# A change to a kernel

A Trainium2 kernel in raw Bass. Each change is traced through the code before it is run; then its result is given, and at the end why.

## The inputs

From the reference program:

~~~python
kernel_name = 'mk_xattn_ffn_d2_seqx_r4_553c8e'
~~~

The reference program's inputs, by name, type and shape:

~~~text
x: float32 [4, 512, 512]
ctx_2048: float32 [4, 512, 512]
mask_Bx1xS2_ff0: float32 [4, 1, 512]
L0_ffn_gate_w: float32 [64, 512]
L0_ffn_w_gate: float32 [64, 512, 352]
L0_ffn_w_up: float32 [64, 512, 352]
L0_ffn_w_down: float32 [64, 352, 512]
L0_ffn_sw_gate: float32 [512, 704]
L0_ffn_sw_up: float32 [512, 704]
L0_ffn_sw_down: float32 [704, 512]
L1_xattn_Wh: float32 [4, 128, 128]
L1_xattn_wg_w: float32 [512, 512]
L1_xattn_wo_w: float32 [512, 512]
L1_xattn_gn_gamma: float32 [512]
L1_xattn_gn_beta: float32 [512]
L1_ffn_router_w: float32 [16, 512]
L1_ffn_e_bias: float32 [16]
L1_ffn_gate_up_proj: float32 [16, 384, 512]
L1_ffn_down_proj: float32 [16, 512, 192]
L1_ffn_shared_gate_w: float32 [192, 512]
L1_ffn_shared_up_w: float32 [192, 512]
L1_ffn_shared_down_w: float32 [512, 192]
~~~

## The kernel

This version passes the check below. Parts that the changes do not touch are left out, as marked.

~~~python
import numpy as np
import concourse.bass as bass
from concourse import mybir
from contextlib import ExitStack
F32 = mybir.dt.float32
BF16 = mybir.dt.bfloat16
I32 = mybir.dt.int32
U32 = mybir.dt.uint32
ALU = mybir.AluOpType
ACT = mybir.ActivationFunctionType
AX = mybir.AxisListType
P = 128
B = 4
S = 512
D = 512
T = B * S
NT = T // P
KC = D // P
TB = S // P
# ... lines 20 to 28 left out
NH, HD = 4, 128
N_TILES0 = E0 * CAP // P
N_TILES1 = T * K1 // P + E1
AHEAD = 2
UNIT = 2 * P
UNITS = T // UNIT
# ... lines 35 to 40 left out
def chunks(width):
    return [(c, min(P, width - c)) for c in range(0, width, P)]
class Chain:
    def __init__(self, eng, sem):
        self.eng, self.sem, self.n = eng, sem, 0
    def __call__(self, ins):
        ins.then_inc(self.sem, 1)
        self.n += 1
        self.eng.wait_ge(self.sem, self.n)
class Program:
    def __init__(self, nc, dram, ctx):
        self.nc, self.dram, self.ctx, self.sems = nc, dram, ctx, []
        self.bank = [ctx.enter_context(nc.psum_tensor(f"bank{i}", [P, 512], F32)) for i in range(8)]
        self.x = self.sb(ctx, "x_res", [P, NT, D])
        self.xnT = None
        self.const = self.sb(ctx, "const", [P, C_ALL])
        self.up = self.sb(ctx, "up", [P, P], BF16)
        self.ones = self.sb(ctx, "ones", [P, P], BF16)
        self.tile_expert = self.sb(ctx, "tile_expert", [P, N_TILES1], I32)
        self.tile_begin = self.sb(ctx, "tile_begin", [P, N_TILES1], I32)
        self.ident = self.const[:, C_ID:C_ID + P]
    def sb(self, ctx, name, shape, dt=F32):
        return ctx.enter_context(self.nc.sbuf_tensor(name, shape, dt))
    def hold_xnT(self, ctx, name):
        self.xnT = self.sb(ctx, name, [P, KC, T])
    def sem(self, name):
        self.sems.append(self.nc.alloc_semaphore(name=name))
        return self.sems[-1]
    def clear_semaphores(self):
        self.nc.clear_and_free_semaphores(self.sems)
        self.nc.all_engine_barrier()
        self.sems = []
def rsqrt_steps(nc, link, out, var, sd, tmp):
    link(nc.vector.reciprocal(out, sd))
    link(nc.vector.tensor_tensor(tmp, out, out, ALU.mult))
    link(nc.vector.tensor_tensor(tmp, tmp, var, ALU.mult))
    link(nc.vector.tensor_scalar(tmp, tmp, -0.5, 1.5, ALU.mult, ALU.add))
    link(nc.vector.tensor_tensor(out, out, tmp, ALU.mult))
def cross_attention(pg):
    nc, x, bank = pg.nc, pg.x, pg.bank
    with ExitStack() as ctx:
        def sb(name, shape, dt=F32):
            return pg.sb(ctx, "xa_" + name, shape, dt)
        c = sb("context", [P, NT, S])
        xh = sb("normed", [P, NT, D])
        mask = sb("mask", [P, B, S])
        qx = sb("qx", [P, 2, TB, D], BF16)
        qc = sb("qc", [P, NT, S], BF16)
        qxT = sb("qxT", [P, 2, KC, P], BF16)
        t = sb("t", [P, 2, TB * D])
# ... lines 91 to 96 stand in the diff
        sd = sb("sd", [P, NT])
        rs = sb("rs", [P, NT])
        tmp = sb("tmp", [P, NT])
        am = sb("am", [P, 2, B])
        amp = sb("amp", [P, 2])
        amax = sb("amax", [P, 2])
        scale = sb("scale", [P, 2])
        undo = sb("undo", [P, 2])
        both = sb("both", [P, 1])
        const_in = pg.sem("xa_const_in")
# ... lines 107 to 112 stand in the diff
        normed = pg.sem("xa_normed")
        masked = pg.sem("xa_masked")
        row_max = pg.sem("xa_row_max")
        all_max = pg.sem("xa_all_max")
        scale_ready = pg.sem("xa_scale_ready")
        scaled = pg.sem("xa_scaled")
        quantised = pg.sem("xa_quantised")
        quantised_b = pg.sem("xa_quantised_b")
# ... lines 121 to 126 stand in the diff
        copied = pg.sem("xa_copied")
        product = pg.sem("xa_product")
        added = pg.sem("xa_added")
        listed = pg.sem("xa_listed")
        zeroed = pg.sem("xa_zeroed")
        zeros = sb("zeros", [P, D])
        bankb = [bank[i][:, :].bitcast(BF16)[:, 0:KC * P].rearrange("p (k t) -> p k t", k=KC) for i in (0, 1)]
        with nc.Block() as block:
            @block.sync
            def _(sp):
                sp.dma_start(pg.const[:], pg.dram["const"]).then_inc(const_in, 16)
                for b in range(B):
                    sp.dma_start(x[:, TB * b:TB * b + TB, :],
                                 pg.dram["x"][b].rearrange("(n p) d -> p n d", p=P)).then_inc(x_in[b], 16)
                for b in range(B):
                    sp.dma_start(c[:, TB * b:TB * b + TB, :],
                                 pg.dram["context"][b].rearrange("(n p) d -> p n d", p=P)).then_inc(c_in[b], 16)
# ... lines 144 to 149 stand in the diff
                sp.wait_ge(listed, 32 + 16 * NT)
            @block.gpsimd
            def _(pool):
                nc.gpsimd.memset(zeros[:], 0.0).then_inc(zeroed, 1)
                pool.wait_ge(row_max, 1)
                nc.gpsimd.partition_all_reduce(amax[:], amp[:], P, bass.bass_isa.ReduceOp.max).then_inc(all_max, 1)
                pool.wait_ge(mask_in, 16)
                pool.wait_ge(normed, NT)
                for b in range(B):
                    for i, dst in ((2 * b, flat(qc, b)), (2 * b + 1, qx[:, b % 2].rearrange("p n d -> p (n d)"))):
                        pool.wait_ge(lifted, i + 1)
                        if i % 2 and b >= 2:
                            pool.wait_ge(turned, TB * (b - 1))
                        nc.gpsimd.tensor_tensor(dst[:, HALF:], t[:, i % 2, HALF:], m[:, i % 2, HALF:],
                                                ALU.subtract).then_inc(lowered, 1)
                        pool.wait_ge(lowered, i + 1)
                        nc.gpsimd.tensor_scalar(dst[:, HALF:], dst[:, HALF:], FP8_MAX, -FP8_MAX, ALU.min,
                                                ALU.max).then_inc(quantised_b, 1)
                    for n in range(TB * b, TB * b + TB):
                        nc.gpsimd.tensor_tensor(x[:, n, :], x[:, n, :], mask[:, n // TB, :], ALU.add).then_inc(masked, 1)
            @block.scalar
            def _(act):
                def copies(b):
                    for n in range(TB * b, TB * b + TB):
                        act.wait_ge(turned, n + 1)
                        if n >= 2:
                            act.wait_ge(product, n - 1)
                        nc.scalar.copy(qxT[:, n % 2], bankb[n % 2]).then_inc(copied, 1)
                for b in range(B):
# ... lines 179 to 190 stand in the diff
                    multiply_scale(2 * b, c[:, four, :].rearrange("p n d -> p (n d)"), scale[:, 1:2])
# ... lines 192 to 197 stand in the diff
                link = Chain(v, dve)
                v.wait_ge(const_in, 16)
                nc.vector.tensor_copy(pg.up[:], pg.const[:, C_UP:C_UP + P])
                nc.vector.memset(pg.ones[:], 1.0)
                link(nc.vector.tensor_copy(identb[:], pg.ident))
                for b in range(B):
                    tiles = range(TB * b, TB * b + TB)
                    four = slice(TB * b, TB * b + TB)
                    v.wait_ge(x_in[b], 16)
                    for n in tiles:
                        last = nc.vector.bn_stats(stats[:, n, :], x[:, n, :])
                    link(last)
                    for n in tiles:
                        last = nc.vector.bn_aggr(mv[:, n, :], stats[:, n, :])
                    link(last)
                    link(nc.vector.tensor_scalar(var[:, four], mv[:, four, 1], LN_EPS, None, ALU.add))
                    nc.vector.tensor_copy(tmp[:, four], var[:, four]).then_inc(var_ready, 1)
                    v.wait_ge(sd_ready, b + 1)
                    rsqrt_steps(nc, link, rs[:, four], var[:, four], sd[:, four], tmp[:, four])
                    for n in tiles:
                        nc.vector.tensor_scalar(xh[:, n, :], x[:, n, :], mv[:, n, 0:1], rs[:, n:n + 1],
                                                ALU.subtract, ALU.mult).then_inc(normed, 1)
                    v.wait_ge(normed, TB * b + TB)
                    nc.vector.tensor_reduce(am[:, 0, b:b + 1], xh[:, four, :], AX.XY, ALU.max,
                                            apply_absolute_value=True)
                for b in range(B):
                    v.wait_ge(c_in[b], 16)
                    last = nc.vector.tensor_reduce(am[:, 1, b:b + 1], c[:, TB * b:TB * b + TB, :], AX.XY, ALU.max,
                                                   apply_absolute_value=True)
                link(last)
                nc.vector.tensor_reduce(amp[:], am[:], AX.X, ALU.max).then_inc(row_max, 1)
                v.wait_ge(all_max, 1)
                link(nc.vector.tensor_scalar(undo[:], amax[:], 1e-12, None, ALU.max))
                link(nc.vector.reciprocal(scale[:], undo[:]))
                link(nc.vector.tensor_scalar(scale[:], scale[:], FP8_MAX, None, ALU.mult))
                link(nc.vector.reciprocal(undo[:], scale[:]))
                link(nc.vector.tensor_tensor(both[:], undo[:, 0:1], undo[:, 1:2], ALU.mult))
                nc.vector.tensor_copy(tmp[:, 0:1], both[:]).then_inc(scale_ready, 1)
                def quantise(i, dst):
                    v.wait_ge(scaled, i + 1)
                    if i >= 2:
                        v.wait_ge(quantised_b, i - 1)
                    bits = tb[:, i % 2, :].bitcast(mybir.dt.uint16)
                    link(nc.vector.tensor_scalar(m[:, i % 2].bitcast(mybir.dt.uint16), bits, EXPONENT_BITS, None,
                                                 ALU.bitwise_and))
                    link(nc.vector.tensor_scalar(m[:, i % 2], m[:, i % 2], MIN_NORMAL, SNAP, ALU.max, ALU.mult))
                    nc.vector.tensor_tensor(t[:, i % 2, :], t[:, i % 2, :], m[:, i % 2], ALU.add).then_inc(lifted, 1)
                    v.wait_ge(lifted, i + 1)
                    link(nc.vector.tensor_tensor(dst[:, 0:HALF], t[:, i % 2, 0:HALF], m[:, i % 2, 0:HALF],
                                                 ALU.subtract))
                    nc.vector.tensor_scalar(dst[:, 0:HALF], dst[:, 0:HALF], FP8_MAX, -FP8_MAX, ALU.min,
                                            ALU.max).then_inc(quantised, 1)
                def add(n):
                    v.wait_ge(product, n + 1)
                    v.wait_ge(masked, n + 1)
                    nc.vector.scalar_tensor_tensor(out=x[:, n, :], in0=bank[2 + n % 2][:], scalar=both[:, 0:1],
                                                   in1=x[:, n, :], op0=ALU.mult, op1=ALU.add).then_inc(added, 1)
                for b in range(B):
                    four = slice(TB * b, TB * b + TB)
                    quantise(2 * b, qc[:, four, :].rearrange("p n d -> p (n d)"))
                    if b >= 2:
                        v.wait_ge(turned, TB * (b - 1))
                    quantise(2 * b + 1, qx[:, b % 2].rearrange("p n d -> p (n d)"))
                    if b >= 1:
                        for n in range(TB * b - TB, TB * b):
                            add(n)
                for n in range(NT - TB, NT):
# ... lines 265 to 270 stand in the diff
                        pe.wait_ge(quantised_b, n // TB * 2 + 2)
                    if n >= 2:
                        pe.wait_ge(copied, n - 1)
                    for k in range(KC):
                        last = nc.tensor.transpose(bankb[n % 2][:, k, :], qx[:, n // TB % 2, n % TB, k * P:(k + 1) * P],
                                                   identb[:])
                    last.then_inc(turned, 1)
                def multiply(n):
                    pe.wait_ge(copied, n + 1)
                    if n >= 2:
                        pe.wait_ge(added, n - 1)
                    for k in range(KC):
# ... lines 283 to 291 stand in the diff
                multiply(NT - 1)
def layernorm(pg, name, rows=None, routed=None, preload=None):
    nc, x, bank = pg.nc, pg.x, pg.bank
    with ExitStack() as ctx:
        xh = pg.sb(ctx, name + "_normed", [P, 4, D])
        y = pg.sb(ctx, name + "_routed", [P, 2, TB, D]) if routed is not None else None
        stats = pg.sb(ctx, name + "_stats", [P, TB, 6])
        mv = pg.sb(ctx, name + "_mv", [P, NT, 2])
        var = pg.sb(ctx, name + "_var", [P, NT])
        sd = pg.sb(ctx, name + "_sd", [P, NT])
        rs = pg.sb(ctx, name + "_rs", [P, NT])
        tmp = pg.sb(ctx, name + "_tmp", [P, NT])
        dve = pg.sem(name + "_dve")
        fetched = [pg.sem(f"{name}_fetched{b}") for b in range(B)]
        summed = pg.sem(name + "_summed")
        var_ready = pg.sem(name + "_var_ready")
        sd_ready = pg.sem(name + "_sd_ready")
        normed = pg.sem(name + "_normed")
        turned = pg.sem(name + "_turned")
        copied = pg.sem(name + "_copied")
        stored = [pg.sem(f"{name}_stored{i}") for i in range(4)]
        with nc.Block() as block:
            if routed is not None:
                @block.gpsimd
                def _(pool):
                    for n in range(NT):
                        b = n // TB
                        pool.wait_ge(fetched[b], 16)
                        nc.gpsimd.tensor_tensor(x[:, n, :], x[:, n, :], y[:, b % 2, n % TB, :], ALU.add
                                                ).then_inc(summed, 1)
            @block.vector
            def _(v):
                link = Chain(v, dve)
                for b in range(B):
                    four = slice(TB * b, TB * b + TB)
                    for n in range(TB):
                        if routed is not None:
                            v.wait_ge(summed, TB * b + n + 1)
                        last = nc.vector.bn_stats(stats[:, n, :], x[:, TB * b + n, :])
                    link(last)
                    for n in range(TB):
                        last = nc.vector.bn_aggr(mv[:, TB * b + n, :], stats[:, n, :])
                    link(last)
                    link(nc.vector.tensor_scalar(var[:, four], mv[:, four, 1], LN_EPS, None, ALU.add))
                    nc.vector.tensor_copy(tmp[:, four], var[:, four]).then_inc(var_ready, 1)
                    v.wait_ge(sd_ready, b + 1)
                    rsqrt_steps(nc, link, rs[:, four], var[:, four], sd[:, four], tmp[:, four])
                    for n in range(TB * b, TB * b + TB):
                        if n >= 4:
                            v.wait_ge(turned, n - 3)
# ... lines 342 to 346 left out
            def _(act):
                for b in range(B):
# ... lines 349 to 351 left out
                    for n in range(TB * b, TB * b + TB):
                        act.wait_ge(turned, n + 1)
                        nc.scalar.copy(pg.xnT[:, :, n * P:(n + 1) * P],
# ... lines 355 to 366 left out
            def _(sp):
                if routed is not None:
                    for b in range(B):
                        if b >= 2:
                            sp.wait_ge(summed, TB * (b - 1))
                        sp.dma_start(y[:, b % 2], routed[b * S:(b + 1) * S, :].rearrange("(n p) d -> p n d", p=P)
# ... lines 373 to 381 left out
class Shared:
    def __init__(self, pg, ctx, layer):
        self.pg, self.nc, self.layer = pg, pg.nc, layer
# ... lines 385 to 402 left out
    def tensor(self, pe, u, piece, xT, xT_in, arrived):
        nc, bank, n = self.nc, self.pg.bank, self.n
        if piece < n:
# ... lines 406 to 408 left out
            elif c == 1:
# ... lines 410 to 435 left out
        nc, bank, x = self.nc, self.pg.bank, self.pg.x
# ... lines 437 to 448 left out
def route0(pg, experts, shared):
    nc, x, bank, dram = pg.nc, pg.x, pg.bank, pg.dram
    E, K = E0, K0
    KEPT = UNITS0 * UNIT // P
    with ExitStack() as ctx:
        def sb(n, shape, dt=F32):
            return pg.sb(ctx, "r0_" + n, shape, dt)
        xnT = sb("xnT", [P, KC, (KEPT + TB) * P])
# ... lines 457 to 469 left out
        at = sb("at", [P, TB, 8])
# ... lines 471 to 475 left out
        before = sb("before", [P, TB + 1, E], BF16)
# ... lines 477 to 500 left out
        with nc.Block() as block:
            @block.sync
            def _(sp):
                sp.dma_start(router[:], dram["router0"]).then_inc(router_in, 16)
                shared.load(sp)
                for b in range(B):
# ... lines 507 to 509 left out
                    for n in range(TB * b, TB * b + TB, 2):
                        if n >= KEPT:
                            sp.wait_ge(copied, n + 2)
                            sp.dma_start(dram["turned_rows"][n // 2], xnT[:, :, column(n):column(n) + UNIT]
# ... lines 514 to 532 left out
            def _(pe):
# ... lines 534 to 541 left out
                def choose(n):
                    pe.wait_ge(copied, n + 1)
                    at = half(n // TB).start + n % TB * E
                    for k in range(KC):
                        last = nc.tensor.matmul(bank[2][:, at:at + E], xnT[:, k, column(n):column(n) + P],
# ... lines 547 to 565 left out
                def piece(g):
                    u = g // STEP
                    shared.tensor(pe, u, g % STEP, xnT[:, :, u * UNIT:(u + 1) * UNIT], copied, 2 * u + 2)
# ... lines 569 to 578 left out
            def _(act):
# ... lines 580 to 583 left out
                def copies(b):
                    for n in range(TB * b, TB * b + TB):
# ... lines 586 to 588 left out
                        nc.scalar.copy(xnT[:, :, column(n):column(n) + P],
                                       bank[n % 2][:].rearrange("p (k t) -> p k t", k=KC)).then_inc(copied, 1)
                    act.wait_ge(routed, b + 1)
                    nc.scalar.copy(logits[:, b % 2], bank[2][:, half(b)].rearrange("p (n e) -> p n e", e=E)
# ... lines 593 to 611 left out
            def _(v):
# ... lines 613 to 634 left out
                def rank(b):
# ... lines 636 to 644 left out
                    link(nc.vector.tensor_copy(at[:], top_at[:]))
                def choose():
                    for n in range(TB):
                        last = nc.vector.tensor_tensor(chosen[:, n], at[:, n, 0:K].unsqueeze(2).to_broadcast([P, K, E]),
# ... lines 649 to 731 left out
def route1(pg, shared):
    nc, x, bank, dram = pg.nc, pg.x, pg.bank, pg.dram
    E, K = E1, K1
    PIECES = shared.n + 2
    with ExitStack() as ctx:
        def sb(n, shape, dt=F32):
            return pg.sb(ctx, "r1_" + n, shape, dt)
        xnT = sb("xnT", [P, KC, T])
# ... lines 740 to 752 left out
        at = sb("at", [P, TB, 8])
# ... lines 754 to 759 left out
        before = sb("before", [P, TB + 1, E], BF16)
# ... lines 761 to 766 left out
        after = sb("after", [P, N_TILES1, E])
# ... lines 768 to 785 left out
        with nc.Block() as block:
# ... lines 787 to 806 left out
            def _(pool):
                for n in range(NT):
                    if n % TB == 0:
                        pool.wait_ge(slots_ready, n // TB + 1)
                    for k in range(K):
                        nc.gpsimd.indirect_dma_start(
                            out=dram["list1"], out_offset=bass.IndirectOffsetOnAxis(ap=slots[:, n, k:k + 1], axis=0),
                            in_=entries[:, n, k, :], in_offset=None, bounds_check=E * T - 1,
# ... lines 815 to 817 left out
            def _(pe):
# ... lines 819 to 826 left out
                def choose(n):
                    pe.wait_ge(copied, n + 1)
                    at = half(n // TB).start + n % TB * E
                    for k in range(KC):
                        last = nc.tensor.matmul(bank[2][:, at:at + E], xnT[:, k, n * P:(n + 1) * P],
# ... lines 832 to 850 left out
                def piece(g):
                    u = g // PIECES
                    shared.tensor(pe, u, g % PIECES, xnT[:, :, u * UNIT:(u + 1) * UNIT], copied, 2 * u + 2)
# ... lines 854 to 866 left out
            def _(act):
# ... lines 868 to 871 left out
                def copies(b):
                    for n in range(TB * b, TB * b + TB):
                        act.wait_ge(turned, n + 1)
                        nc.scalar.copy(xnT[:, :, n * P:(n + 1) * P],
# ... lines 876 to 893 left out
            def _(v):
# ... lines 895 to 916 left out
                def rank(b):
# ... lines 918 to 928 left out
                    link(nc.vector.tensor_copy(at[:], top_at[:]))
                def choose():
                    for n in range(TB):
                        last = nc.vector.tensor_tensor(chosen[:, n], at[:, n, 0:K].unsqueeze(2).to_broadcast([P, K, E]),
# ... lines 933 to 960 left out
                def find_slots(b):
# ... lines 962 to 971 left out
                    link(nc.vector.scalar_tensor_tensor(out=slot[:], in0=at[:, :, 0:K], scalar=float(T), in1=slot[:],
                                                        op0=ALU.mult, op1=ALU.add))
                    nc.vector.tensor_copy(slots[:, TB * b:TB * b + TB, :], slot[:]).then_inc(slots_ready, 1)
                def place_tiles():
# ... lines 976 to 995 left out
                    link(nc.vector.scalar_tensor_tensor(out=begin[:], in0=te[:], scalar=float(T), in1=begin[:],
                                                        op0=ALU.mult, op1=ALU.add))
                    link(nc.vector.tensor_scalar(begin[:], begin[:], float(E * T), None, ALU.min))
# ... lines 999 to 1033 left out
        self.nc, self.dram = pg.nc, pg.dram
# ... lines 1035 to 1049 left out
def experts_and_shared0(pg, weights, shared):
    nc, bank, dram = pg.nc, pg.bank, pg.dram
# ... lines 1052 to 1055 left out
    with ExitStack() as ctx:
        def sb(n, shape, dt=F32):
            return pg.sb(ctx, "e0_" + n, shape, dt)
# ... lines 1059 to 1087 left out
        with nc.Block() as block:
# ... lines 1089 to 1124 left out
            def _(pool):
                def gather(j, i):
# ... lines 1127 to 1133 left out
                    nc.gpsimd.indirect_dma_start(
                        out=rows[i][:], out_offset=None, in_=dram["rows"],
                        in_offset=bass.IndirectOffsetOnAxis(ap=ids[i][:, 0:1], axis=0),
                        bounds_check=T - 1, oob_is_err=False).then_inc(rows_in[i], 16)
                def add(j, i):
# ... lines 1139 to 1146 left out
                    for e in range(2):
# ... lines 1148 to 1150 left out
                        nc.gpsimd.indirect_dma_start(
                            out=dram["total0"],
                            out_offset=bass.IndirectOffsetOnAxis(ap=targets[i][:, e:e + 1], axis=0),
                            in_=y[i][e * M:(e + 1) * M, :], in_offset=None, bounds_check=T + P - 1,
# ... lines 1155 to 1224 left out
            def _(act):
                def copy_xT(j):
                    act.wait_ge(row_turned, j + 1)
                    nc.scalar.copy(xT[:], bank[2][:].rearrange("p (k t) -> p k t", k=KC)).then_inc(xT_ready, 1)
# ... lines 1229 to 1251 left out
            def _(v):
                def multiply(j):
                    v.wait_ge(silued, j + 1)
                    nc.vector.tensor_tensor(h[:], silu[:], bank[1][:, 0:W], ALU.mult).then_inc(h_ready, 1)
# ... lines 1256 to 1261 left out
                with v.Fori(0, UNITS - UNITS0) as u:
                    for r in range(STEP):
                        j = u * STEP + r
                        multiply(j)
                        shared.vector(v, u + UNITS0, r)
                        copy_hT(j)
def expert_tiles1(pg, total):
    nc, bank, dram = pg.nc, pg.bank, pg.dram
    n_tiles, W, EARLY = N_TILES1, I1, 8
# ... lines 1271 to 1274 left out
    with ExitStack() as ctx:
        def sb(n, shape, dt=F32):
            return pg.sb(ctx, name + n, shape, dt)
# ... lines 1278 to 1309 left out
        with nc.Block() as block:
            @block.sync
            def _(sp):
# ... lines 1313 to 1330 left out
                def load_entries(j, i):
# ... lines 1332 to 1334 left out
                    begin = sp.value_load(pg.tile_begin[0:1, bass.ds(j, 1)], min_val=0, max_val=E1 * T)
# ... lines 1336 to 1342 left out
                for j in range(2, 2 + EARLY):
# ... lines 1344 to 1350 left out
                with sp.Fori(1, (n_tiles - EARLY) // 2) as q:
                    load_entries(2 * q + EARLY, 0)
                    load_entries(2 * q + EARLY + 1, 1)
                    pair(q)
                with sp.Fori((n_tiles - EARLY) // 2, n_tiles // 2 - 1) as q:
# ... lines 1356 to 1360 left out
            def _(pool):
                def gather(j, i, again=True):
# ... lines 1363 to 1369 left out
                    nc.gpsimd.indirect_dma_start(
                        out=rows[i][:], out_offset=None, in_=dram["rows"],
                        in_offset=bass.IndirectOffsetOnAxis(ap=ids[i][:, 0:1], axis=0),
                        bounds_check=T - 1, oob_is_err=False).then_inc(rows_in[i], 16)
                def add(j, i):
# ... lines 1375 to 1381 left out
                    nc.gpsimd.indirect_dma_start(
                        out=total, out_offset=bass.IndirectOffsetOnAxis(ap=targets[i][:, 0:1], axis=0),
                        in_=y[i][:], in_offset=None, bounds_check=T + P - 1, compute_op=ALU.add).then_inc(added, 16)
# ... lines 1385 to 1453 left out
            def _(act):
                def copy_xT(j, i):
                    act.wait_ge(row_turned, done(j))
                    act.wait_ge(gated, done(j) - 2)
                    nc.scalar.copy(xT[:, i], bank[4][:].rearrange("p (k t) -> p k t", k=KC)).then_inc(xT_ready, 1)
                def silus(j, i):
                    act.wait_ge(gated, done(j))
                    act.wait_ge(h_ready, done(j) - 2)
                    nc.scalar.activation(silu[:, i, :], bank[i][:, 0:W], ACT.Silu).then_inc(silued, 1)
                def store(j, i):
                    act.wait_ge(downed, done(j))
                    act.wait_ge(sums_done, j + 1)
                    nc.scalar.activation(y[i][:], bank[6 + i][:], ACT.Copy,
                                         scale=entries[:, j, 1:2].bitcast(F32)).then_inc(y_ready, 1)
                act.sem_inc(xT_ready, AHEAD)
                act.sem_inc(y_ready, AHEAD)
                copy_xT(0, 0)
                silus(0, 0)
                copy_xT(1, 1)
                with act.Fori(0, n_tiles // 2 - 1) as q:
                    silus(2 * q + 1, 1)
                    copy_xT(2 * q + 2, 0)
                    store(2 * q, 0)
                    silus(2 * q + 2, 0)
                    copy_xT(2 * q + 3, 1)
                    store(2 * q + 1, 1)
                silus(n_tiles - 1, 1)
                store(n_tiles - 2, 0)
                store(n_tiles - 1, 1)
            @block.vector
            def _(v):
                def multiply(j, i):
                    v.wait_ge(silued, j + 1)
                    v.wait_ge(h_turned, done(j) - 2)
                    nc.vector.tensor_tensor(h[:, i, :], silu[:, i, :], bank[i][:, W:2 * W], ALU.mult).then_inc(h_ready, 1)
                def copy_hT(j):
                    v.wait_ge(h_turned, done(j))
                    v.wait_ge(downed, done(j) - 1)
                    nc.vector.tensor_copy(hT[0:piece], bank[5][0:piece, 0:NP * P].rearrange("p (c t) -> p c t", c=NP)
                                          ).then_inc(hT_ready, 1)
                v.sem_inc(h_ready, AHEAD)
                v.sem_inc(hT_ready, AHEAD)
                multiply(0, 0)
                with v.Fori(0, n_tiles // 2 - 1) as q:
                    copy_hT(2 * q)
                    multiply(2 * q + 1, 1)
                    copy_hT(2 * q + 1)
                    multiply(2 * q + 2, 0)
                copy_hT(n_tiles - 2)
                multiply(n_tiles - 1, 1)
                copy_hT(n_tiles - 1)
class Retention:
    def __init__(self, pg, outer, ctx):
# ... lines 1507 to 1519 stand in the diff
        self.load(sp, 1, 1)
def retention(pg):
    with ExitStack() as outer:
        with ExitStack() as ctx:
            heads = Retention(pg, outer, ctx)
            layernorm(pg, "ln1", routed=pg.dram["total0"], preload=heads.preload)
            retention_heads(pg, ctx, heads)
        with ExitStack() as ctx:
            retention_out(pg, ctx, heads.o)
def retention_heads(pg, ctx, heads):
# ... lines 1530 to 1539 stand in the diff
    scored = pg.sem("rt_scored")
    decayed = pg.sem("rt_decayed")
    made_positive = pg.sem("rt_made_positive")
    weighed = pg.sem("rt_weighed")
    mixed = pg.sem("rt_mixed")
    o_ready = pg.sem("rt_o_ready")
    ones_ready = pg.sem("rt_ones_ready")
    with nc.Block() as block:
# ... lines 1548 to 1555 stand in the diff
            nc.gpsimd.memset(aT[:], 1.0).then_inc(ones_ready, 1)
# ... lines 1557 to 1590 stand in the diff
                head(2 * q, 0)
                head(2 * q + 1, 1)
        @block.scalar
        def _(act):
            act.sem_inc(drained, 4)
# ... lines 1596 to 1606 stand in the diff
                for j in range(TB):
                    act.wait_ge(mixed, h * TB + j + 1)
                    nc.scalar.copy(o_view[:, :, j, bass.ds(h * HD, HD)],
                                   bank[6 + j % 2][:].rearrange("p (b e) -> p b e", b=B)).then_inc(o_ready, 1)
        @block.vector
        def _(v):
            v.sem_inc(decayed, 2)
            v.wait_ge(ones_ready, 1)
            def head(h, i):
                for t in range(TB):
                    v.wait_ge(scored, h * TB + t + 1)
                    cols = slice(t * P, S)
                    nc.vector.tensor_tensor(aT[:, t, cols], bank[4 + t % 2][:, cols], decay[i][:, t, cols],
                                            ALU.mult).then_inc(decayed, 1)
                    v.wait_ge(made_positive, h * TB + t + 1)
                    nc.vector.tensor_scalar(aT[:, t, cols], aT[:, t, cols], 1.0, None, ALU.max).then_inc(weighed, 1)
            with v.Fori(0, NH // 2) as q:
                head(2 * q, 0)
                head(2 * q + 1, 1)
def retention_out(pg, ctx, o):
    nc, x, xnT, bank, dram = pg.nc, pg.x, pg.xnT, pg.bank, pg.dram
    def sb(n, shape, dt=F32):
        return pg.sb(ctx, "ro_" + n, shape, dt)
    wg = sb("wg", [P, KC, D])
    wo = sb("wo", [P, KC, D])
    gamma = sb("gamma", [P, D])
    beta = sb("beta", [P, D])
    wy = sb("wy", [P, 2, D])
    wyT = sb("wyT", [P, 2, KC, P])
    stats = sb("stats", [P, NT, 6])
    mv = sb("mv", [P, NT, 2])
    var = sb("var", [P, NT])
    sd = sb("sd", [P, NT])
    rs = sb("rs", [P, NT])
    tmp = sb("tmp", [P, NT])
    wg_in, wo_in, gb_in = pg.sem("ro_wg_in"), pg.sem("ro_wo_in"), pg.sem("ro_gb_in")
    dve = pg.sem("ro_dve")
    var_ready, sd_ready = pg.sem("ro_var_ready"), pg.sem("ro_sd_ready")
    centred = pg.sem("ro_centred")
    scaled = pg.sem("ro_scaled")
    normed = pg.sem("ro_normed")
    gated = pg.sem("ro_gated")
    wy_ready = pg.sem("ro_wy_ready")
    turned = pg.sem("ro_turned")
    copied = pg.sem("ro_copied")
    product = pg.sem("ro_product")
    added = pg.sem("ro_added")
    with nc.Block() as block:
        @block.sync
        def _(sp):
# ... lines 1657 to 1669 left out
        def _(act):
            act.wait_ge(var_ready, 1)
            nc.scalar.activation(sd[:], var[:], ACT.Sqrt).then_inc(sd_ready, 1)
            for n in range(NT):
# ... lines 1674 to 1676 left out
                nc.scalar.copy(wyT[:, n % 2], bank[2 + n % 2][:].rearrange("p (k t) -> p k t", k=KC)).then_inc(copied, 1)
# ... lines 1678 to 1707 left out
        def _(pe):
            pe.wait_ge(wg_in, 16)
            def gate(n):
                if n >= 2:
                    pe.wait_ge(wy_ready, n - 1)
                for k in range(KC):
                    last = nc.tensor.matmul(bank[n % 2][:], xnT[:, k, n * P:(n + 1) * P], wg[:, k, :],
# ... lines 1715 to 1724 left out
            def multiply(n):
                pe.wait_ge(copied, n + 1)
                if n >= 2:
                    pe.wait_ge(added, n - 1)
                for k in range(KC):
                    last = nc.tensor.matmul(bank[4 + n % 2][:], wyT[:, n % 2, k, :], wo[:, k, :],
                                            start=(k == 0), stop=(k == KC - 1))
                last.then_inc(product, 1)
# ... lines 1733 to 1735 left out
            for n in range(NT):
# ... lines 1737 to 1739 left out
                multiply(n)
def copy_rows(pg, rows, out):
    nc = pg.nc
    done = pg.sem("out_done")
    with nc.Block() as block:
        @block.sync
        def _(sp):
            for b in range(B):
                sp.dma_start(out[b * S:(b + 1) * S, :], rows[b * S:(b + 1) * S, :]).then_inc(done, 16)
# ... lines 1749 to 1761 left out
        pg = Program(nc, dram, ctx)
# ... lines 1763 to 1779 left out
def decay_table():
    gamma = (1.0 - 2.0 ** (-5.0 - np.arange(NH, dtype=np.float32))).astype(np.float32)
    at = np.arange(S, dtype=np.float32)
    expo = at[None, :] - at[:, None]
    d = np.where(expo[None] <= 0, np.power(gamma[:, None, None], np.minimum(expo, 0)[None]), np.float32(0)).astype(np.float32)
    d = d / np.sqrt(d.sum(axis=-1, dtype=np.float32))[:, None, :] / np.sqrt(np.float32(HD))
    return np.ascontiguousarray(d.transpose(0, 2, 1).reshape(NH, TB, P, S).transpose(0, 2, 1, 3)).astype(np.float32)
# ... lines 1787 to 1793 left out
    return c
def unused_slots(partition):
    return np.stack([T + partition, np.zeros_like(partition)], axis=1).astype(np.int32)
def rows_first(w):
    *lead, k, n = w.shape
    return np.ascontiguousarray(np.swapaxes(w.reshape(*lead, k // P, P, n), -3, -2))
def kernel(**inputs):
    import concourse.bacc as bacc
    from concourse.bass_utils import run_bass_kernel_spmd
    a = {k: np.asarray(v) for k, v in inputs.items()}
    gate_up0 = rows_first(np.concatenate([a["L0_ffn_w_gate"], a["L0_ffn_w_up"]], axis=2))
    gate_up0 = gate_up0.reshape(E0 // 2, 2, P, KC, 2 * I0).transpose(0, 2, 1, 3, 4)
    down0 = a["L0_ffn_w_down"]
    full0 = I0 // P * P
    down1 = a["L1_ffn_down_proj"].transpose(0, 2, 1)
    arrays = {
        "x": a["x"],
        "context": a["ctx_2048"],
        "contextT": a["ctx_2048"].transpose(2, 0, 1).reshape(NH, HD, T),
        "mask": np.broadcast_to(a["mask_Bx1xS2_ff0"].reshape(1, B * S), (P, B * S)),
        "const": constants(),
        "router0": rows_first(a["L0_ffn_gate_w"].T),
        "router1": rows_first(a["L1_ffn_router_w"].T),
        "e_bias": np.broadcast_to(a["L1_ffn_e_bias"].reshape(1, E1), (P, E1)),
        "shared_gate_up0": rows_first(np.concatenate([a["L0_ffn_sw_gate"], a["L0_ffn_sw_up"]], axis=1)),
        "shared_down0": a["L0_ffn_sw_down"],
        "shared_gate_up1": rows_first(np.concatenate([a["L1_ffn_shared_gate_w"].T, a["L1_ffn_shared_up_w"].T], axis=1)),
        "shared_down1": a["L1_ffn_shared_down_w"].T,
        "gate_up0": gate_up0,
        "down0": down0[:, :full0].reshape(E0 // 2, 2, full0 // P, P, D).transpose(0, 3, 1, 2, 4),
        "down_rest0": down0[:, full0:].reshape(E0 // 2, 2, I0 - full0, D).transpose(0, 2, 1, 3),
        "gate_up1": rows_first(a["L1_ffn_gate_up_proj"].transpose(0, 2, 1)).reshape(E1, P, KC, 2 * I1),
        "down1": down1.reshape(E1, 2, I1 // 2, D).transpose(0, 2, 1, 3).reshape(E1, I1 // 2, 2, D),
        "wh": a["L1_xattn_Wh"],
        "wg": rows_first(a["L1_xattn_wg_w"]),
        "wo": rows_first(a["L1_xattn_wo_w"]),
        "gamma": np.broadcast_to(a["L1_xattn_gn_gamma"].reshape(1, D), (P, D)),
        "beta": np.broadcast_to(a["L1_xattn_gn_beta"].reshape(1, D), (P, D)),
        "decay": decay_table(),
        "unused0": unused_slots(np.arange(N_TILES0 * P) // N_TILES0),
        "unused1": unused_slots(np.arange(E1 * T + P) % P),
    }
    nc = bacc.Bacc("TRN2", target_bir_lowering=False, num_devices=1)
    dram, sent = {}, {}
    for name, v in arrays.items():
        v = np.ascontiguousarray(v)
        sent[f"in_{name}"] = v
        dram[name] = nc.dram_tensor(f"in_{name}", v.shape, mybir.dt.from_np(v.dtype), kind="ExternalInput").ap()
    dram["rows"] = nc.dram_tensor("rows", (T, D), F32).ap()
# ... lines 1843 to 1848 stand in the diff
    build(nc, dram, out)
    r = run_bass_kernel_spmd(nc, [sent], core_ids=[0])
    return np.asarray(r.results[0]["out"]).reshape(B, S, D)
~~~

## The check

Each version is built for the chip and then run in the instruction-level simulator with its race detector on. The run must end, and the outputs must be finite and agree with the reference within bounds. A version can fail by a data race, a semaphore race, a deadlock, NaN or inf, wrong values, a read of memory that it has not written, or a refusal by the build. The simulator fills memory that was never written with NaN and refuses most reads of bytes that still belong to an earlier tile.

## Change 1, to the kernel above

~~~diff
--- before.py
+++ after.py
@@ -91,6 +91,9 @@
         tb = sb("tb", [P, 2, TB * D], BF16)
         m = sb("m", [P, 2, TB * D], BF16)
         identb = sb("identb", [P, P], BF16)
+        wh = sb("wh", [P, NH, HD])
+        cT = sb("cT", [P, T])
+        staged = [sb(f"staged{i}", [P, S]) for i in range(4)]
         stats = sb("stats", [P, NT, 6])
         mv = sb("mv", [P, NT, 2])
         var = sb("var", [P, NT])
@@ -107,6 +110,11 @@
         x_in = [pg.sem(f"xa_x_in{b}") for b in range(B)]
         c_in = [pg.sem(f"xa_c_in{b}") for b in range(B)]
         mask_in = pg.sem("xa_mask_in")
+        head_in = pg.sem("xa_head_in")
+        projected = pg.sem("xa_projected")
+        staged_ready = pg.sem("xa_staged_ready")
+        item_stored = [pg.sem(f"xa_item_stored{i}") for i in range(4)]
+        ITEMS = 2 * TB
         dve = pg.sem("xa_dve")
         var_ready = pg.sem("xa_var_ready")
         sd_ready = pg.sem("xa_sd_ready")
@@ -121,6 +129,10 @@
         lifted = pg.sem("xa_lifted")
         lowered = pg.sem("xa_lowered")
         HALF = TB * D * 9 // 16
+        EARLY = 16
+        def later(b):
+            each = (NH * ITEMS - EARLY) // B
+            return range(EARLY + b * each, EARLY + (b + 1) * each)
         def flat(buf, b):
             return buf[:, TB * b:TB * b + TB, :].rearrange("p n d -> p (n d)")
         turned = pg.sem("xa_turned")
@@ -144,6 +156,18 @@
                 sp.dma_start(mask[:], pg.dram["mask"].rearrange("p (b d) -> p b d", b=B)).then_inc(mask_in, 16)
                 for layer in range(2):
                     sp.dma_start(pg.dram[f"list{layer}"], pg.dram[f"unused{layer}"]).then_inc(listed, 16)
+                sp.dma_start(wh[:], pg.dram["wh"].rearrange("h d e -> d h e")).then_inc(head_in, 16)
+                for h in range(NH):
+                    if h:
+                        sp.wait_ge(projected, h * ITEMS)
+                    sp.dma_start(cT[:], pg.dram["contextT"][h]).then_inc(head_in, 16)
+                    for r in range(ITEMS):
+                        g = h * ITEMS + r
+                        sp.wait_ge(staged_ready, g + 1)
+                        to = pg.dram["keys"][h][:, r * S:(r + 1) * S] if r < TB else pg.dram["values"][h][:, r - TB, :]
+                        sp.dma_start(to, staged[g % 4][:]).then_inc(item_stored[g % 4], 16)
+                for i in range(4):
+                    sp.wait_ge(item_stored[i], 16 * (NH * ITEMS // 4))
                 sp.wait_ge(zeroed, 1)
                 for n in range(NT):
                     sp.dma_start(pg.dram["total0"][n * P:(n + 1) * P, :], zeros[:]).then_inc(listed, 16)
@@ -179,12 +203,19 @@
                     act.wait_ge(var_ready, b + 1)
                     nc.scalar.activation(sd[:, TB * b:TB * b + TB], var[:, TB * b:TB * b + TB],
                                          ACT.Sqrt).then_inc(sd_ready, 1)
+                def stage(items):
+                    for g in items:
+                        act.wait_ge(projected, g + 1)
+                        if g >= 4:
+                            act.wait_ge(item_stored[g % 4], 16 * (g // 4))
+                        nc.scalar.copy(staged[g % 4][:], bank[4 + g % 4][:]).then_inc(staged_ready, 1)
                 def multiply_scale(i, src, s):
                     if i >= 2:
                         act.wait_ge(quantised, i - 1)
                         act.wait_ge(quantised_b, i - 1)
                     nc.scalar.activation(tb[:, i % 2, :], src, ACT.Copy, scale=s)
                     nc.scalar.activation(t[:, i % 2, :], src, ACT.Copy, scale=s).then_inc(scaled, 1)
+                stage(range(EARLY))
                 act.wait_ge(scale_ready, 1)
                 for b in range(B):
                     four = slice(TB * b, TB * b + TB)
@@ -192,6 +223,7 @@
                     multiply_scale(2 * b + 1, xh[:, four, :].rearrange("p n d -> p (n d)"), scale[:, 0:1])
                     if b:
                         copies(b - 1)
+                    stage(later(b))
                 copies(B - 1)
             @block.vector
             def _(v):
@@ -265,6 +297,22 @@
                     add(n)
             @block.tensor
             def _(pe):
+                def project(items):
+                    for g in items:
+                        h, r = g // ITEMS, g % ITEMS
+                        if r == 0:
+                            pe.wait_ge(head_in, 16 * (h + 2))
+                        if g >= 4:
+                            pe.wait_ge(staged_ready, g - 3)
+                        if r < TB:
+                            last = nc.tensor.matmul(bank[4 + g % 4][:], wh[:, h, :], cT[:, r * S:(r + 1) * S],
+                                                    start=True, stop=True)
+                        else:
+                            for b in range(B):
+                                at = b * S + (r - TB) * P
+                                last = nc.tensor.matmul(bank[4 + g % 4][:, b * HD:(b + 1) * HD], cT[:, at:at + P],
+                                                        wh[:, h, :], start=True, stop=True)
+                        last.then_inc(projected, 1)
                 def turn(n):
                     if n % TB == 0:
                         pe.wait_ge(quantised, n // TB * 2 + 2)
@@ -283,9 +331,12 @@
                         last = nc.tensor.matmul(bank[2 + n % 2][:], qxT[:, n % 2, k, :], qc[:, n // TB * TB + k, :],
                                                 start=(k == 0), stop=(k == KC - 1))
                     last.then_inc(product, 1)
+                project(range(EARLY))
                 for n in range(NT):
-                    if n % TB == 0 and n:
-                        multiply(n - 1)
+                    if n % TB == 0:
+                        project(later(n // TB))
+                        if n:
+                            multiply(n - 1)
                     turn(n)
                     if n % TB:
                         multiply(n - 1)
@@ -1507,13 +1558,15 @@
         self.pg = pg
         self.o = pg.sb(outer, "rt_o", [P, NT, D])
         self.wh = [pg.sb(ctx, f"rt_wh{i}", [P, HD]) for i in range(2)]
-        self.cT = [pg.sb(ctx, f"rt_cT{i}", [P, T]) for i in range(2)]
+        self.kT = [pg.sb(ctx, f"rt_kT{i}", [P, T]) for i in range(2)]
+        self.vals = [pg.sb(ctx, f"rt_vals{i}", [P, TB, B * HD]) for i in range(2)]
         self.decay = [pg.sb(ctx, f"rt_decay{i}", [P, TB, S]) for i in range(2)]
         self.head_in = [pg.sem(f"rt_head_in{i}") for i in range(2)]
     def load(self, sp, h, i):
         dram = self.pg.dram
         sp.dma_start(self.wh[i][:], dram["wh"][h]).then_inc(self.head_in[i], 16)
-        sp.dma_start(self.cT[i][:], dram["contextT"][h]).then_inc(self.head_in[i], 16)
+        sp.dma_start(self.kT[i][:], dram["keys"][h]).then_inc(self.head_in[i], 16)
+        sp.dma_start(self.vals[i][:], dram["values"][h]).then_inc(self.head_in[i], 16)
         sp.dma_start(self.decay[i][:], dram["decay"][h]).then_inc(self.head_in[i], 16)
     def preload(self, sp):
         self.load(sp, 0, 0)
@@ -1530,10 +1583,8 @@
     nc, xnT, bank, dram = pg.nc, pg.xnT, pg.bank, pg.dram
     def sb(n, shape, dt=F32):
         return pg.sb(ctx, "rt_" + n, shape, dt)
-    o, wh, cT, decay, head_in = heads.o, heads.wh, heads.cT, heads.decay, heads.head_in
+    o, wh, kT, vals, decay, head_in = heads.o, heads.wh, heads.kT, heads.vals, heads.decay, heads.head_in
     qT = sb("qT", [P, T])
-    kT = sb("kT", [P, T])
-    vals = sb("vals", [P, TB, B * HD])
     aT = sb("aT", [P, TB, S])
     projected = pg.sem("rt_projected")
     drained = pg.sem("rt_drained")
@@ -1548,8 +1599,7 @@
         @block.sync
         def _(sp):
             for h in range(2, NH):
-                sp.wait_ge(projected, (h - 1) * 12)
-                sp.wait_ge(weighed, (h - 1) * TB)
+                sp.wait_ge(mixed, (h - 1) * TB)
                 heads.load(sp, h, h % 2)
         @block.gpsimd
         def _(pool):
@@ -1557,34 +1607,23 @@
         @block.tensor
         def _(pe):
             def head(h, i):
-                pe.wait_ge(head_in[i], (h - i) * 24 + 48)
-                for r in range(12):
-                    pe.wait_ge(drained, h * 12 + r + 1)
-                    b = r % 4
-                    if r < 4:
-                        last = nc.tensor.matmul(bank[b][:], wh[i][:], xnT[:, h, b * S:(b + 1) * S],
-                                                start=True, stop=True)
-                    elif r < 8:
-                        last = nc.tensor.matmul(bank[b][:], wh[i][:], cT[i][:, b * S:(b + 1) * S],
-                                                start=True, stop=True)
-                    else:
-                        for bb in range(B):
-                            t0 = bb * S + b * P
-                            last = nc.tensor.matmul(bank[b][:, bb * HD:(bb + 1) * HD], cT[i][:, t0:t0 + P], wh[i][:],
-                                                    start=True, stop=True)
-                    last.then_inc(projected, 1)
-                pe.wait_ge(drained, h * 12 + 12 + 4)
+                pe.wait_ge(head_in[i], (h - i) * 32 + 64)
+                for b in range(B):
+                    pe.wait_ge(drained, h * B + b + 1)
+                    nc.tensor.matmul(bank[b][:], wh[i][:], xnT[:, h, b * S:(b + 1) * S],
+                                     start=True, stop=True).then_inc(projected, 1)
+                pe.wait_ge(drained, h * B + B + 4)
                 for t in range(TB):
                     pe.wait_ge(decayed, h * TB + t + 1)
                     for b in range(B):
-                        last = nc.tensor.matmul(bank[4 + t % 2][:, t * P:S], kT[:, b * S + t * P:b * S + t * P + P],
+                        last = nc.tensor.matmul(bank[4 + t % 2][:, t * P:S], kT[i][:, b * S + t * P:b * S + t * P + P],
                                                 qT[:, b * S + t * P:(b + 1) * S], start=(b == 0), stop=(b == B - 1))
                     last.then_inc(scored, 1)
                 pe.wait_ge(weighed, h * TB + TB)
                 for j in range(TB):
                     pe.wait_ge(o_ready, h * TB + j + 1)
                     for t in range(TB):
-                        last = nc.tensor.matmul(bank[6 + j % 2][:], aT[:, t, j * P:(j + 1) * P], vals[:, t, :],
+                        last = nc.tensor.matmul(bank[6 + j % 2][:], aT[:, t, j * P:(j + 1) * P], vals[i][:, t, :],
                                                 start=(t == 0), stop=(t == TB - 1))
                     last.then_inc(mixed, 1)
             with pe.Fori(0, NH // 2) as q:
@@ -1596,11 +1635,9 @@
             act.sem_inc(o_ready, 2)
             o_view = o[:].rearrange("p (b j) d -> p b j d", b=B)
             with act.Fori(0, NH) as h:
-                for r in range(12):
-                    act.wait_ge(projected, h * 12 + r + 1)
-                    b = r % 4
-                    dst = qT[:, b * S:(b + 1) * S] if r < 4 else kT[:, b * S:(b + 1) * S] if r < 8 else vals[:, b, :]
-                    nc.scalar.copy(dst, bank[b][:]).then_inc(drained, 1)
+                for b in range(B):
+                    act.wait_ge(projected, h * B + b + 1)
+                    nc.scalar.copy(qT[:, b * S:(b + 1) * S], bank[b][:]).then_inc(drained, 1)
                 for t in range(TB):
                     act.wait_ge(decayed, h * TB + t + 3)
                     nc.scalar.activation(aT[:, t, t * P:S], aT[:, t, t * P:S], ACT.Abs).then_inc(made_positive, 1)
@@ -1843,6 +1880,8 @@
     dram["turned_rows"] = nc.dram_tensor("turned_rows", (UNITS, P, KC, UNIT), F32).ap()
     for layer, slots in ((0, N_TILES0 * P), (1, E1 * T + P)):
         dram[f"list{layer}"] = nc.dram_tensor(f"list{layer}", (slots, 2), I32).ap()
+    dram["keys"] = nc.dram_tensor("keys", (NH, P, T), F32).ap()
+    dram["values"] = nc.dram_tensor("values", (NH, P, TB, B * HD), F32).ap()
     dram["total0"] = nc.dram_tensor("total0", (T + P, D), F32).ap()
     dram["total1"] = nc.dram_tensor("total1", (T + P, D), F32).ap()
     out = nc.dram_tensor("out", (T, D), F32, kind="ExternalOutput").ap()
~~~

### Trace

1. The diff, in order.
 - cross_attention gains SBUF `wh`, `cT` and `staged[0..3]`.
 - It gains semaphores `head_in`, `projected`, `staged_ready` and `item_stored[0..3]`, with ITEMS = 8.
 - `later(b)` splits the items after EARLY = 16.
 - SP loads `wh` and each head's `cT`, and stores the items to DRAM `keys` and `values`.
 - ACT gains `stage`, copying banks 4..7 to `staged`.
 - PE gains `project`, writing banks 4..7.
 - Retention replaces `cT` with two `kT` and two `vals` buffers, loaded by DMA.
 - SP's reload wait becomes `mixed`.
 - PE projects only q, with new counts for `head_in`, `drained` and `projected`; ACT drains only q.
 - Two DRAM tensors are added.

2. Space. `wh` takes 4·128·4 = 2048 B, `cT` 8192 B and `staged` 4·2048 = 8192 B, so growth is 18432 B. The visible large buffers are x, c and xh at 98304; mask 8192; qx 8192; qc 16384; qxT 2048; t 16384; tb 8192; m 8192; zeros 2048. They sum to 167936, and 186368 with the growth. Small tensors and `const` (C_ALL is left out) come on top, against about 208 KiB = 212992 B usable. There is ample room unless `xnT` is already held; the place of `hold_xnT` is left out. The attribute starts as None and this phase does not use it. In retention the heads phase drops 16384 (cT) + 8192 + 8192 and adds 16384 + 16384: equal. During layernorm the growth is 16384, giving x, xnT and o 98304 + heads 50176 + xh 8192 + y 16384 = 173056 plus small tensors, which fits.

3. Items. `each` = (32 − 16)//4 = 4, so `later` gives 16–19, 20–23, 24–27 and 28–31. With EARLY, all 32 items occur once and in order on both PE and ACT. SP stores g = 0..31. No count is missing.

4. Can `wh` or `cT` be read early, or `cT` be overwritten early? PE waits `head_in, 16 * (h + 2)`: 32 for h=0, after both transfers in full, then 48, 64 and 80. The load for h is issued after `projected, h * ITEMS`. At h=1 that is 8, meaning the matmuls 0..7 are complete, and the 32 was reached earlier. Thus no two transfers fill in for each other's count at any threshold. `projected` rides on the matmul itself, and the Trainium skill's TensorE page says matmuls complete in program order, so the three earlier matmuls of a values item are covered too.

5. Banks 4..7. At g=4 PE waits `staged_ready` 1, which is the copy of item 0 from bank 4. At g=31 it waits 28, the copy of item 27 from bank 7. ACT reads after `projected, g + 1`. In this phase transposes use banks 0 and 1 and products use 2 and 3, so no other engine meets these banks. The value matmuls write four disjoint column ranges, each start=True; clearing bits leaves data intact, and nothing is accumulated onto the earlier ranges.

6. `staged`. At g=4 ACT waits `item_stored[0]` ≥ 16, at g=31 `item_stored[3]` ≥ 112. On one slot the next store needs the next copy, which needed the previous store, so each semaphore has one store in flight. SP reads after `staged_ready, g + 1`. The last waits are 16·8 = 128 on each, so all `keys` and `values` bytes have landed before SP leaves the block.

7. Could the new waits close a cycle? The first 16 items need only SP, PE and ACT once ACT has passed its `var_ready` waits, which need Vector. ACT's item 8 needs head 1, whose load needs `projected` 8 after SP's stores of 0..7, all of which ACT has staged or can stage. SP has issued the x, c and mask loads earlier in its stream, so vector and pool do not wait behind them.
 PE at n=0 runs items 16–19, needing `staged_ready` 13..16 from the early block and `head_in` 64, whose load needs `projected` 16 and `staged_ready` 16. No later ACT work is involved.

8. Middle trip. PE at n=4 runs 20–23, needing `staged_ready` up to 20; ACT staged 16–19 at the end of b=0, before `copies(0)`. ACT in b=1 does scales 2 and 3, then `copies(0)`, needing `turned` 4 and `product` 2. PE has given `multiply(1)` at n=2 and `turn(3)` before n=4. `multiply(2)` needs `added` 1, which vector reaches after `quantise(3)`; that needs `scaled` 4, issued by ACT before `copies(0)`. No cycle.

9. Head 3. PE at n=8 needs `head_in` 80, hence SP past item 23 and `staged_ready` 24. ACT stages 20–23 at the end of b=1, needing `projected` 24 from PE at n=4 and `item_stored` 80 from SP's stores of 16–19. `turn(6)` and the rest need `copies(1)`, later on ACT, which is reachable. At n=12, items 28–31 need `staged_ready` 28, given at the end of b=2; `copies(1)` before it needs `turned` 8 and `product` 6, both from before n=8. The last stage needs `projected` 32, issued at n=12 ahead of `multiply(11)`. ACT's preceding `copies(2)` needs `product` up to 10, from `multiply(9)` at n=10. Closed.

10. Values. Key item r is whᵀ·cT over columns r·512..+512, the old `kT` slice. Value item r−4 uses `at = b * S + (r - TB) * P`, the old `t0` with its two names exchanged, and lands in `values[h][:, r - TB, :]`, the old `vals[:, b, :]`. The wh view `d h e` gives `wh[:, h, :]` equal to `dram["wh"][h]`. Shapes are [128, 512] on both sides of each store.

11. Retention loads. Four DMAs give 64 per load. The wait is (h − i)·32 + 64: heads 0 and 1 wait 64, heads 2 and 3 wait 128. Correct. Are buffers free at `mixed, (h - 1) * TB`? For h=2 that is 4, so head 0's last matmul is done. `vals`, `kT` and `wh` are then read out by PE in order. Vector's read of `decay` precedes `weighed` 4 through `decayed`, `made_positive` and the wait on them, and PE waited on `weighed` before mixing. The removed `weighed` wait is implied. Also, PE passed head 0's wait before load 2 increments.

12. `drained`. It starts at 4. Head 1, bank 0 waits 5: head 0's first copy. The last bank of head 3 waits 16: initial 4 plus head 2's copies. The wait before scoring is h·4 + 8: 8 for h=0, all four q slices copied. ACT's overwrite of qT for head 1 needs `projected` 5, a matmul issued and completed after head 0's scoring. `projected` totals 16 on both sides.

13. Forecast. The riskiest accesses are retention's DMA reads of DRAM `keys` and `values`, closed by the `item_stored` waits at 128 at the end of the SP program, and the reuse of `vals[i]`, closed by `mixed`. No step leaves a race, cycle or wrong index. The residual doubt is the unseen sizes in step 2. The expected result is a pass.

Verdict before the run: it passes the check (chance of passing: 90 in 100).

### Result

The version passed the check.

## Why change 1 passed

A near version deadlocked:

~~~text
DeadlockException: Deadlock detected!
simulate(): machine quiescent with 39 timeline(s) still parked — deadlock:
  core 0 I-111: parked on SemWait { wait: SyncWait { sync_type: semaphore, id: 112, ant_name: Some("xa_staged_ready"), wait_mode: sem_ge_imm, wait_value: Some(21), wait_reg: None }, receive_overhead_ns: 0 }
  core 0 I-190: parked on SemWait { wait: SyncWait { sync_type: semaphore, id: 128, ant_name: Some("xa_lifted"), wait_mode: sem_ge_imm, wait_value: Some(5), wait_reg: None }, receive_overhead_ns: 35 }
[cut]
~~~

From that version to this one:

~~~diff
--- before.py
+++ after.py
@@ -222,7 +222,7 @@
                     multiply_scale(2 * b, c[:, four, :].rearrange("p n d -> p (n d)"), scale[:, 1:2])
                     multiply_scale(2 * b + 1, xh[:, four, :].rearrange("p n d -> p (n d)"), scale[:, 0:1])
-                    stage(later(b))
                     if b:
                         copies(b - 1)
+                    stage(later(b))
                 copies(B - 1)
             @block.vector
~~~

The easiest place to break was the order of ACT's two jobs inside its batch loop. In the passing version `stage(later(b))` follows `copies(b - 1)`.

At b=1, `stage` first waits `projected` 21. PE issues item 20 only at n=4, after `turn(0)` to `turn(3)` and `multiply(0)` to `multiply(2)`. Those need `copied`: `multiply(0)` waits `copied` 1, and `turn(2)` does too. Only `copies(0)` supplies it, and it now comes first. `copies(0)` itself needs `turned` 4 and `product` 2, which PE gives by n=3 without items 20 to 23.

The near version had the two swapped. ACT waits for `projected` 21, while PE sits in `multiply(0)` waiting for `copied` 1, whose increment stands behind ACT's wait. The message fits. `xa_staged_ready` 21 is SP's wait for item 20, and `xa_lifted` 5 is Pool's wait for i=4, which Vector does not reach: after `quantise(3)` it stands in `add(0)`, waiting for `product` 1 from the blocked `multiply(0)`, and ACT has not issued scale 4 either. The ACT and PE waits are likely among the cut lines. The rule comes from the code: each engine's waits block everything after them in its own program.

On a chip. No chip run of this version is shown, and a pass in the simulator leaves that open.

The trace in hindsight. The forecast was right. Step 8 decided it: it places `stage` 16–19 before `copies(0)` and shows that `copies(0)` needs only PE work from before n=4. Step 9 does the same for b=2 and b=3.

One false number is in step 12: "16: initial 4 plus head 2's copies". The 16 is the initial 4 plus the 12 copies of heads 0, 1 and 2; the conclusion stands.

Recounted and correct: 186368 and 173056 bytes, `item_stored` 112 and 128, and `head_in` 64 and 128. Step 2 rested on left-out sizes (C_ALL, the place of `hold_xnT`). The pass settles that the build finds the space. Step 13 named the DMA reads as riskiest, whereas the near run shows ACT's order was the narrow place.

To carry over. When filler work is added to two in-order engines that already hand tiles to each other, compare its place in both programs. For the first steady trip, check that the consumer's new wait does not stand before the increment that the producer needs to reach the new item.
